# A change to a kernel

A Trainium2 kernel in raw Bass. Each change is traced through the code before it is run; then its result is given, and at the end why.

## The inputs

From the reference program:

~~~python
kernel_name = 'mk_conv_seq_d2_conv_nchw512_r2_c64233'
~~~

The reference program's inputs, by name, type and shape:

~~~text
x: float32 [8, 256, 48, 48]
L0_conv_Wk: float32 [256, 256]
L0_conv_bk: float32 [256]
L0_conv_Wq: float32 [256, 256]
L0_conv_bq: float32 [256]
L0_conv_Wv: float32 [256, 256]
L0_conv_bv: float32 [256]
L0_conv_Wp: float32 [256, 256]
L0_conv_bp: float32 [256]
L1_conv_w_qkv: float32 [768, 256]
L1_conv_w_dw: float32 [768, 1, 5, 5]
L1_conv_w_pw: float32 [96, 8, 8]
L1_conv_w_proj: float32 [256, 512]
L1_conv_bn_gamma: float32 [256]
L1_conv_bn_beta: float32 [256]
~~~

## The kernel

This version passes the check below. Parts that the changes do not touch are left out, as marked.

~~~python
from contextlib import ExitStack
import concourse.bass as bass
from concourse import mybir
from concourse.alu_op_type import AluOpType as ALU
ACT = mybir.ActivationFunctionType
F32 = mybir.dt.float32
F32R = mybir.dt.float32r
AX = mybir.AxisListType
P = 128
NIMG, C, H, W = 8, 256, 48, 48
HW = H * W
CT = C // P
CHUNK = 8 * W
NCH = HW // CHUNK
HEADS0, HD0 = 8, 32
PAIR = 2 * P
NPAIR = HW // PAIR
DIM, SCALE5, PAD = 8, 5, 2
HP, WP = H + 2 * PAD, W + 2 * PAD
NU = 6
PARTS = (1, 2, 1, 2, 0, 0)
HALVES = (0, 0, 1, 1, 0, 1)
EPS_ATT, EPS_BN = 1e-15, 1e-5
DY_PE = 3
NSH = 4
HALF = H // 2
RROWS = HALF + DY_PE - 1
DVE_TAPS = [(dy, dx) for dy in range(SCALE5) for dx in range(SCALE5) if not (dy < DY_PE and dx < NSH)]
NT = len(DVE_TAPS)
DG, AG = 10, HW // (2 * P)
DFIRST = PAD * WP - (DG * 2 * P - H * WP) // 2
assert DFIRST >= 0 and DFIRST + DG * 2 * P <= HP * WP and DFIRST + DG * 2 * P >= (PAD + H) * WP
PRODUCTS = ((0, 0, 0), (0, 1, 0), (2, 0, 1), (2, 1, 1))
SEG = (0, DG, DG + AG, 2 * DG + AG)
NTR = 2 * (DG + AG)
def slot_of(product):
    _, source, half = PRODUCTS[product]
    return 2 * source + half
def wait_count(eng, sem, value):
    if isinstance(value, int) and value <= 0:
        return
    eng.wait_ge(sem, value)
def settle(eng, value):
    return value if isinstance(value, int) else eng.snap(value)
def image_of(array, i):
    return array[i] if isinstance(i, int) else array[bass.ds(i, 1)].rearrange("o p c t -> p (o c) t")
def phase_l0(nc, dram, sem):
    with ExitStack() as ctx:
        def sb(name, shape, dtype=F32):
            return ctx.enter_context(nc.sbuf_tensor(name, shape, dtype))
        def ps(name, shape):
            return ctx.enter_context(nc.psum_tensor(name, shape, F32))
        xs = sb("xs", [P, 2, CT, HW])
        xhi = sb("xhi", [P, 2, CT, HW], F32R)
        xlo = sb("xlo", [P, 2, CT, HW], F32R)
        wkqv = sb("wkqv", [P, CT, 3 * C])
        whi = sb("whi", [P, CT, 3 * C], F32R)
        wlo = sb("wlo", [P, CT, 3 * C], F32R)
        wp = sb("wp", [P, CT, C])
        bqv = sb("bqv", [P, 2, C])
        bkp = sb("bkp", [P, 2, CT])
        ident = sb("ident0", [P, P])
        mask32 = sb("mask32", [P, P])
# ... lines 64 to 81 left out
        ep = ps("ep", [P, 2, 512])
        def ebank(n):
            return ep[:, n % 2, :].rearrange("p (t c) -> p t c", t=2)
        (w_in, w_hi, w_lo, x_in0, x_in1, x_out0, x_out1, hi_ready, lo_ready, k_filled, k_freed, nmax_ready, exp_done,
         qv_filled, v_done, q_added, e_filled, e_freed, ctx_step, ctx_masked, rk_ready, m_filled, mt_ready, mthi_ready, mtlo_ready, qnlo_ready, q_maxed,
         q_shifted, q_exp, q_summed, q_recip, q_ready, x_filled, x1_done) = (
            sem(f"l0_{n}") for n in (
                "w_in w_hi w_lo x_in0 x_in1 x_out0 x_out1 hi_ready lo_ready k_filled k_freed nmax_ready exp_done "
                "qv_filled v_done q_added e_filled e_freed ctx_step ctx_masked rk_ready m_filled mt_ready mthi_ready mtlo_ready qnlo_ready q_maxed "
                "q_shifted q_exp q_summed q_recip q_ready x_filled x1_done").split())
        x_in, x_out = (x_in0, x_in1), (x_out0, x_out1)
        NW = 6
        NE = 2 * NPAIR
        NK = CT * NCH
        PIECES = 4
        PIECE = HW // PIECES
        def piece(array, par, s):
            return array[:, par, :, s * PIECE:(s + 1) * PIECE]
        def split_input(eng, par, it):
            eng.wait_ge(x_in[1 - par], (it + 1 + par) * 16)
            return 1 - par
        block = ctx.enter_context(nc.Block())
        @block.sync
        def _(sp):
            for par in range(2):
                sp.dma_start(xs[:, par], dram["x"][par]).then_inc(x_in[par], 16)
                if par == 0:
                    for dst, name in ((wkqv, "wkqv"), (wp, "wp"), (bqv, "bqv"), (bkp, "bkp"),
                                      (ident, "ident"), (mask32, "mask32")):
                        sp.dma_start(dst[:], dram[name]).then_inc(w_in, 16)
            with sp.Fori(0, NIMG // 2 - 1) as it:
                for par in range(2):
                    written = sp.snap((2 * it + par + 1) * NPAIR)
                    stored = sp.snap((it + 1) * 16)
                    here = sp.snap(2 * it + par)
                    there = sp.snap(2 * it + par + 2)
                    sp.wait_ge(x1_done, written)
                    sp.dma_start(image_of(dram["x1"], here),
                                 xs[:, par]).then_inc(x_out[par], 16)
                    sp.wait_ge(x_out[par], stored)
                    sp.dma_start(xs[:, par], image_of(dram["x"], there)).then_inc(x_in[par], 16)
            for par in range(2):
                n = NIMG - 2 + par
                sp.wait_ge(x1_done, (n + 1) * NPAIR)
                sp.dma_start(dram["x1"][n], xs[:, par]).then_inc(x_out[par], 16)
            for par in range(2):
                sp.wait_ge(x_out[par], 16 * NIMG // 2)
# ... lines 129 to 238 left out
                    image(2 * it + par, par)
        @block.scalar
        def _(act):
            act.wait_ge(w_in, 16 * NW)
            nc.scalar.copy(whi[:], wkqv[:]).then_inc(w_hi, 1)
            def high(par, s):
                nc.scalar.copy(piece(xhi, par, s), piece(xs, par, s)).then_inc(hi_ready, 1)
            act.wait_ge(x_in[0], 16)
            for s in range(PIECES):
                high(0, s)
            def image(n, par, it, nxt):
                def exponentials(g):
                    act.wait_ge(e_filled, n * NE + g + 1)
                    wait_count(act, ctx_step, n * NPAIR + g - 1)
                    nc.scalar.copy(ekT[:, g % 2], ebank(g)).then_inc(e_freed, 1)
                def exp_q(g):
                    act.wait_ge(q_shifted, n * NPAIR + g + 1)
# ... lines 256 to 298 left out
        def _(pool):
            def image(n):
                for g in range(NPAIR):
                    pool.wait_ge(q_recip, n * NPAIR + g + 1)
                    qh = qs[:, g].rearrange("p t h d -> p (t h) d")
                    nc.gpsimd.tensor_tensor(qh, qh, qrc[:, g % 2].rearrange("p (h o) -> p h o", o=1).to_broadcast(
                        [P, 2 * HEADS0, HD0]), ALU.mult).then_inc(q_ready, 1)
            image(0)
            with pool.Fori(1, NIMG) as n:
                image(n)
        @block.vector
        def _(dve):
            dve.wait_ge(w_in, 16 * NW)
            dve.wait_ge(w_hi, 1)
            nc.vector.tensor_tensor(wlo[:], wkqv[:], whi[:].bitcast(F32), ALU.subtract).then_inc(w_lo, 1)
            def low(n, par, s):
                dve.wait_ge(hi_ready, n * PIECES + s + 1)
                nc.vector.tensor_tensor(piece(xlo, par, s), piece(xs, par, s), piece(xhi, par, s).bitcast(F32),
                                        ALU.subtract).then_inc(lo_ready, 1)
            for s in range(PIECES):
                low(0, 0, s)
            def image(n, par, nxt):
                def values(g):
                    dve.wait_ge(qv_filled, n * NPAIR + g + 1)
                    if g == 0:
                        wait_count(dve, ctx_step, n * NPAIR)
                    nc.vector.tensor_tensor(vT[:, 2 * g:2 * g + 2, :], qv[:, 2 * (g % 2):2 * (g % 2) + 2, C:2 * C],
                                            bqv[:, 1:2, :].to_broadcast([P, 2, C]), ALU.add).then_inc(v_done, 1)
                def shift_q(g):
                    if g == 0:
# ... lines 329 to 389 left out
                    image(2 * it + par, par, True)
            for par in range(2):
                image(NIMG - 2 + par, par, par == 0)
def phase_l1(nc, dram, sem, bnst):
    with ExitStack() as ctx:
        def sb(name, shape, dtype=F32):
            return ctx.enter_context(nc.sbuf_tensor(name, shape, dtype))
        def ps(name, shape):
            return ctx.enter_context(nc.psum_tensor(name, shape, F32))
        x1 = sb("x1", [P, CT, HW])
        wqkv = sb("wqkv", [P, CT, NU, P])
        wproj = sb("wproj", [P, 4, C])
        pwbd = sb("pwbd", [P, NU, P])
        dws = sb("dws", [P, NU, SCALE5 * SCALE5])
        pw4 = sb("pw4", [P, NU * 4, 32])
        dw4 = sb("dw4", [P, NU * 4, DY_PE])
        w4 = sb("w4", [P, NU * 4, DY_PE, 32])
        ident = sb("ident1", [P, P])
        mask8 = sb("mask8", [P, P])
        headsel = sb("headsel", [P, 2, 32])
        spread = sb("spread", [P, 2, 4, P], F32R)
        qpad = sb("qpad", [P, 2, HP * WP + NSH])
        rep = sb("rep", [P, 2, 4, RROWS * WP])
        acc = sb("acc", [P, 2, HW])
        kva = sb("kva", [P, 2, HW])
        q = sb("q", [P, 4, HW])
        kvT = sb("kvT", [P, 2, 2, 2, P + 1])
        vkraw = sb("vkraw", [P, 2, P + 1])
        vkm = sb("vkm", [P, 2, P])
# ... lines 419 to 426 left out
        tr = ps("tr", [P, 2, 512])
        vk = ps("vk", [P, 512])
        ao = ps("ao", [P, 512])
        (w_in, x_in, zeroed, ones_set, w4_ready, pj_filled, pj_freed, rep_in0, rep_in1, tap_done,
         cv_filled, cv_freed, tr_filled, tr_freed, vk_step, vk_freed,
         vkm_ready, dsel_ready, sa_filled, sa_freed, sb_filled, sb_freed, den_filled, den_freed, r_ready,
         bc_filled, bc_freed, q_copied, rhi_ready, rlo_ready, spread_ready, y_filled, y_freed, bn_done, y_out) = (
            sem(f"l1_{n}") for n in (
                "w_in x_in zeroed ones_set w4_ready pj_filled pj_freed rep_in0 rep_in1 tap_done "
                "cv_filled cv_freed tr_filled tr_freed vk_step vk_freed "
                "vkm_ready dsel_ready sa_filled sa_freed sb_filled sb_freed den_filled den_freed r_ready "
                "bc_filled bc_freed q_copied rhi_ready rlo_ready spread_ready y_filled y_freed bn_done y_out").split())
        rep_in = (rep_in0, rep_in1)
        NW = 10
        NDEN = NCH // 2
        Y_CHUNKS = {0: (0, 1), 2: (2, 3), 3: (4, 5)}
        def padded(b):
            return qpad[:, b, 0:HP * WP].rearrange("p (r c) -> p r c", r=HP)
        def bc_bank(j):
            return (pj if j < 2 else cv)[:, j % 2]
        def y_bank(k):
            return (tr if k % 4 < 2 else cv)[:, k % 2]
        def shares(groups):
            return [range(groups * c // NCH, groups * (c + 1) // NCH) for c in range(NCH)]
        def unit_at(i, u):
            return (i, u) if u < NU else (i + 1, u - NU)
        block = ctx.enter_context(nc.Block())
        @block.sync
        def _(sp):
            sp.dma_start(x1[:], dram["x1"][0]).then_inc(x_in, 16)
            for dst, name in ((wqkv, "wqkv"), (wproj, "wproj"), (pwbd, "pwbd"), (dws, "dws"), (pw4, "pw4"),
                              (dw4, "dw4"), (ident, "ident"), (mask8, "mask8"), (headsel, "headsel"),
                              (acc[:, 0, 0:8 * P].rearrange("p (c j h) -> p c j h", c=2, j=4), "spread")):
                sp.dma_start(dst if name == "spread" else dst[:], dram[name]).then_inc(w_in, 16)
            def image(i, nxt):
                for u in range(NU):
                    v_proj = settle(sp, i * (NU * NCH) + (u + 1) * NCH)
                    v_half = [settle(sp, (NU * i + u - 1) * NCH + 3 * (h + 1))
                              for h in range(2)]
                    if u - 2 in Y_CHUNKS and not (isinstance(i, int) and i == 0):
                        chunks = Y_CHUNKS[u - 2]
                        v_y = settle(sp, 2 * NCH * (i - 1) + 2 * (chunks[-1] + 1))
                        at = settle(sp, i - 1)
                        sp.wait_ge(y_freed, v_y)
                        store_y(at, chunks)
                    if u == NU - 1 and nxt:
                        v_x = settle(sp, i * (NU * NCH) + NU * NCH)
                        at = settle(sp, i + 1)
                        sp.wait_ge(pj_filled, v_x)
                        sp.dma_start(x1[:], image_of(dram["x1"], at)).then_inc(x_in, 16)
                    sp.wait_ge(pj_freed, v_proj)
                    for h in range(2):
                        wait_count(sp, cv_filled, v_half[h])
                        for b in range(4):
                            for s in range(NSH):
                                first = h * HALF * WP + s
                                sp.dma_start(rep[32 * s:32 * s + 32, h, b, :],
                                             qpad[32 * b:32 * b + 32, u % 2, first:first + RROWS * WP]
                                             ).then_inc(rep_in[h], 16)
            def store_y(at, chunks):
                span = slice(chunks[0] * CHUNK, (chunks[-1] + 1) * CHUNK)
                sp.dma_start(image_of(dram["y"], at)[:, :, span], q[:, 2:4, span]).then_inc(y_out, 16)
            image(0, True)
            with sp.Fori(1, NIMG - 1) as i:
                image(i, True)
            image(NIMG - 1, False)
            sp.wait_ge(y_freed, 2 * NCH * NIMG)
            store_y(NIMG - 1, range(NCH))
            sp.wait_ge(y_out, 16 * (len(Y_CHUNKS) * (NIMG - 1) + 1))
        @block.tensor
        def _(pe):
            pe.wait_ge(w_in, 16 * NW)
            pe.wait_ge(w4_ready, 1)
            pe.wait_ge(spread_ready, 1)
            def project(i, u, chunks=range(NCH)):
                if u == 0:
                    pe.wait_ge(x_in, 16 * i + 16)
                for c in chunks:
                    g = i * (NU * NCH) + u * NCH + c
                    wait_count(pe, pj_freed, g - 1)
                    if u == 2 and c == 0:
                        wait_count(pe, bc_freed, 4 * NCH * i)
                    for kc in range(CT):
                        mm = nc.tensor.matmul(pj[:, c % 2, :CHUNK], wqkv[:, kc, u, :],
                                              x1[:, kc, c * CHUNK:(c + 1) * CHUNK],
                                              start=(kc == 0), stop=(kc == CT - 1))
                    mm.then_inc(pj_filled, 1)
            def convolve(i, u, chunks=range(NCH)):
                for c in chunks:
                    half, row = c // (NCH // 2), 8 * (c % (NCH // 2))
                    if c % (NCH // 2) == 0:
                        pe.wait_ge(rep_in[half], (i * NU + u + 1) * (16 * 16))
                    wait_count(pe, cv_freed, i * (NU * NCH) + u * NCH + c - 1)
                    if u == 0 and c == 0:
                        wait_count(pe, bc_freed, 4 * NCH * i)
                    if 1 <= u <= 3 and c == 0:
                        wait_count(pe, y_freed, 2 * NCH * i - (4 if u == 3 else 8))
                    if u == 4 and c == 0:
                        wait_count(pe, y_freed, 2 * NCH * i)
                    if c == 0:
                        pe.wait_ge(tap_done, (i * NU + u + 1) * NT)
                    for b in range(4):
                        taps = rep[:, half, b, :].rearrange("p (r c) -> p r c", c=WP)
                        for dy in range(DY_PE):
                            nc.tensor.matmul(cv[32 * b:32 * b + 32, c % 2, :CHUNK], w4[:, 4 * u + b, dy, :],
                                             taps[:, row + dy:row + dy + 8, 0:W],
                                             start=(dy == 0), stop=False, skip_group_check=True)
                    mm = nc.tensor.matmul(cv[:, c % 2, :CHUNK], pwbd[:, u, :], acc[:, u % 2, c * CHUNK:(c + 1) * CHUNK],
                                          start=False, stop=True, skip_group_check=True)
                    mm.then_inc(cv_filled, 1)
# ... lines 537 to 540 left out
                def step(g):
                    pe.wait_ge(tr_freed, base + g + 1)
                    if g == 0:
                        wait_count(pe, vk_freed, i * 4 + p)
                        pe.wait_ge(ones_set, 1)
                    for t in range(2):
                        mm = nc.tensor.matmul(vk[:, 0:P + 1], kvT[:, g % 2, 0, t, 0:P], kvT[:, g % 2, 1, t, :],
                                              start=(g == 0 and t == 0), stop=(g == last and t == 1))
                    mm.then_inc(vk_step, 1)
# ... lines 550 to 570 left out
            def turn_product(i, p):
                pe.wait_ge(vkm_ready, 4 * i + p + 1)
                if p == 1:
                    pe.wait_ge(sa_freed, 4 * i + p)
                else:
                    wait_count(pe, sb_freed, 4 * i + p)
                nc.tensor.transpose(ao[:, 0:P], vkm[:, p % 2, :], ident[:]).then_inc(sa_filled, 1)
            def project_product(i, p):
                pe.wait_ge(sa_freed, 4 * i + max(p + 1, 2))
                wait_count(pe, sb_freed, 4 * i + p)
                nc.tensor.matmul(ao[:, P:P + C], vkmT[:, p % 2, :], wproj[:, slot_of(p), :],
                                 start=True, stop=True, skip_group_check=True).then_inc(sb_filled, 1)
# ... lines 583 to 636 left out
            def image(i, prev, nxt):
                for u in range(NU):
                    if u == 0 and prev:
                        attend(i - 1, True)
                    elif u == 0:
                        product(i, 0, range(DG))
                    if u in (4, 5):
                        turn_product(i, u - 2)
                    for c, groups in enumerate(shares(DG)):
                        convolve(i, u, [c])
                        if u == 2:
                            product(i, 2, groups)
                    for c, groups in enumerate(shares(AG)):
                        if u + 2 < NU or nxt:
                            project(*unit_at(i, u + 2), [c])
                        if u in (1, 4):
# ... lines 653 to 665 left out
                        project_product(i, 3)
            project(0, 0)
            project(0, 1)
            image(0, False, True)
            with pe.Fori(1, NIMG - 1) as i:
                image(i, True, True)
            image(NIMG - 1, True, False)
            attend(NIMG - 1, False)
            output(NIMG - 1, range(NCH), None)
        @block.scalar
        def _(act):
            act.wait_ge(w_in, 16 * NW)
            nc.scalar.copy(spread[:], acc[:, 0, 0:8 * P].rearrange("p (c j h) -> p c j h", c=2, j=4)
                           ).then_inc(spread_ready, 1)
            act.wait_ge(zeroed, 1)
            def project(i, u, chunks=range(NCH)):
                if chunks[0] == 0 and not (isinstance(i, int) and i == 0 and u < 2):
                    act.wait_ge(tap_done, (i * NU + u - 1) * NT)
                    for h in range(2):
                        act.wait_ge(rep_in[h], (i * NU + u - 1) * 256)
                    if u in (0, 1):
                        act.wait_ge(tr_filled, i * NTR - AG)
                    if u in (2, 3):
                        act.wait_ge(tr_filled, i * NTR + DG)
                    if u in (4, 5):
                        act.wait_ge(tr_filled, i * NTR + SEG[3])
                    if u == 0 or u == 1:
                        wait_count(act, q_copied, 2 * (i - 1) + u + 1)
                for c in chunks:
                    act.wait_ge(pj_filled, i * (NU * NCH) + u * NCH + c + 1)
                    src = pj[:, c % 2, :CHUNK]
                    dst = padded(u % 2)[:, PAD + 8 * c:PAD + 8 * c + 8, PAD:PAD + W]
                    nc.scalar.copy(dst, src.rearrange("p (r c) -> p r c", c=W)).then_inc(pj_freed, 1)
# ... lines 699 to 703 left out
            def convolve(i, u, chunks=range(NCH)):
                if chunks[0] == 0:
                    if u < 4:
                        wait_count(act, tr_filled, i * NTR + (SEG[2] if u >= 2 else 0))
                    else:
                        wait_count(act, y_out, 16 * len(Y_CHUNKS) * i)
                for c in chunks:
                    if u == 4:
                        wait_count(act, bn_done, 2 * NCH * (i - 1) + 2 * c + 2)
                    act.wait_ge(cv_filled, i * (NU * NCH) + u * NCH + c + 1)
                    span = slice(c * CHUNK, (c + 1) * CHUNK)
                    if PARTS[u] == 0:
                        dst = q[:, 2 + HALVES[u], span]
                    else:
                        dst = kva[:, PARTS[u] - 1, span]
                    nc.scalar.activation(dst, cv[:, c % 2, :CHUNK], ACT.Copy if PARTS[u] == 2 else ACT.Relu
                                         ).then_inc(cv_freed, 1)
            def product(i, p, groups):
                _, source, _ = PRODUCTS[p]
                last = (DG if source == 0 else AG) - 1
                base = i * NTR + SEG[p]
                for g in groups:
                    act.wait_ge(tr_filled, base + g + 1)
                    wait_count(act, vk_step, base + (g - 1 if g >= 2 else 0))
                    bank = tr[:, g % 2, :].rearrange("p (x t c) -> p x t c", x=2, t=2)
                    if source == 0:
                        nc.scalar.activation(kvT[:, g % 2, 0, :, 0:P], bank[:, 0], ACT.Relu)
                        nc.scalar.copy(kvT[:, g % 2, 1, :, 0:P], bank[:, 1]).then_inc(tr_freed, 1)
                    else:
                        nc.scalar.copy(kvT[:, g % 2, :, :, 0:P], bank).then_inc(tr_freed, 1)
                    if g == last:
                        act.wait_ge(vk_step, base + last + 1)
                        wait_count(act, dsel_ready, 4 * i + p - 1)
                        nc.scalar.copy(vkraw[:, p % 2, :], vk[:, 0:P + 1]).then_inc(vk_freed, 1)
            def attend(i, between):
                groups = ((0, 1), (2, 3), (4, 5, 6))
                for d in range(NDEN):
                    if between:
                        product(i + 1, 0, groups[d])
                    act.wait_ge(r_ready, i * NDEN + d + 1)
                    wait_count(act, bc_filled, 4 * NCH * i + (8 if d == 2 else 0))
                    nc.scalar.copy(rhi[:, d % 2, :], rcp[:, d * CHUNK:(d + 1) * CHUNK]).then_inc(rhi_ready, 1)
                if between:
                    product(i + 1, 0, range(groups[-1][-1] + 1, DG))
            def turn_product(i, p):
                act.wait_ge(sa_filled, 4 * i + p + 1)
                nc.scalar.copy(vkmT[:, p % 2, :], ao[:, 0:P]).then_inc(sa_freed, 1)
            def project_product(i, p):
                act.wait_ge(sb_filled, 4 * i + p + 1)
                if not (isinstance(i, int) and i == 0):
                    act.wait_ge(y_filled, 2 * NCH * i)
                nc.scalar.copy(mt[:, slot_of(p), :], ao[:, P:P + C]).then_inc(sb_freed, 1)
            def output(i, chunks):
                for c in chunks:
                    for m in range(CT):
                        act.wait_ge(y_filled, 2 * NCH * i + 2 * c + 2)
                        nc.scalar.copy(q[:, 2 + m, c * CHUNK:(c + 1) * CHUNK], y_bank(2 * c + m)[:, :CHUNK]
                                       ).then_inc(y_freed, 1)
            def image(i, prev, nxt):
                for u in range(NU):
                    if u == 0 and prev:
                        attend(i - 1, True)
                    elif u == 0:
                        product(i, 0, range(DG))
                    if u in (4, 5):
                        turn_product(i, u - 2)
                    for c, groups in enumerate(shares(DG)):
                        convolve(i, u, [c])
                        if u == 2:
                            product(i, 2, groups)
                    for c, groups in enumerate(shares(AG)):
                        if u + 2 < NU or nxt:
                            project(*unit_at(i, u + 2), [c])
                        if u in (1, 4):
# ... lines 778 to 792 left out
                        project_product(i, 3)
            project(0, 0)
            project(0, 1)
            image(0, False, True)
            with act.Fori(1, NIMG - 1) as i:
                image(i, True, True)
            image(NIMG - 1, True, False)
            attend(NIMG - 1, False)
            output(NIMG - 1, range(NCH))
        @block.gpsimd
        def _(pool):
            nc.gpsimd.memset(qpad[:], 0.0).then_inc(zeroed, 1)
            nc.gpsimd.memset(kvT[:, :, 1, :, P:P + 1], 1.0).then_inc(ones_set, 1)
            pool.wait_ge(w_in, 16 * NW)
            def image(i):
                for p in range(4):
                    pool.wait_ge(vk_freed, 4 * i + p + 1)
                    if p >= 2:
                        pool.wait_ge(sa_filled, 4 * i + p - 1)
                    else:
                        wait_count(pool, sa_filled, 4 * i)
                    nc.gpsimd.tensor_tensor(vkm[:, p % 2, :], vkraw[:, p % 2, 0:P], mask8[:], ALU.mult).then_inc(vkm_ready, 1)
                    wait_count(pool, den_filled, NDEN * i)
                    nc.gpsimd.tensor_tensor(dsel[:, slot_of(p)].rearrange("p e h -> p (e h)"),
                                            headsel[:].rearrange("p e h -> p (e h)"),
                                            vkraw[:, p % 2, P:P + 1].to_broadcast([P, 64]), ALU.mult
                                            ).then_inc(dsel_ready, 1)
            def attend(i):
                for d in range(NDEN):
                    pool.wait_ge(rhi_ready, i * NDEN + d + 1)
                    wait_count(pool, bc_filled, 4 * NCH * i + (8 if d == 2 else 0))
                    nc.gpsimd.tensor_tensor(rlo[:, d % 2, :], rcp[:, d * CHUNK:(d + 1) * CHUNK],
                                            rhi[:, d % 2, :].bitcast(F32), ALU.subtract).then_inc(rlo_ready, 1)
            image(0)
            with pool.Fori(1, NIMG) as i:
                attend(i - 1)
                image(i)
            attend(NIMG - 1)
        @block.vector
        def _(dve):
            dve.wait_ge(w_in, 16 * NW)
            dve.wait_ge(spread_ready, 1)
            nc.vector.tensor_tensor(w4[:], pw4[:].rearrange("p b (o c) -> p b o c", o=1).to_broadcast([P, NU * 4, DY_PE, 32]),
                                    dw4[:].rearrange("p b (r o) -> p b r o", o=1).to_broadcast([P, NU * 4, DY_PE, 32]),
                                    ALU.mult).then_inc(w4_ready, 1)
            def taps(i, u, between=None):
                dve.wait_ge(pj_freed, i * (NU * NCH) + (u + 1) * NCH)
                wait_count(dve, cv_filled, (i * NU + u - 1) * NCH)
                a = acc[:, u % 2].rearrange("p (r c) -> p r c", c=W)
                for k, (dy, dx) in enumerate(DVE_TAPS):
                    if between and k == NT // 3:
                        between()
                    src = padded(u % 2)[:, dy:dy + H, dx:dx + W]
                    w = dws[:, u, SCALE5 * dy + dx:SCALE5 * dy + dx + 1]
                    if k == 0:
                        op = nc.vector.tensor_scalar(a, src, w, None, ALU.mult)
                    else:
                        dve.wait_ge(tap_done, (i * NU + u) * NT + k)
                        op = nc.vector.scalar_tensor_tensor(out=a, in0=src, scalar=w, in1=a, op0=ALU.mult, op1=ALU.add)
                    op.then_inc(tap_done, 1)
# ... lines 853 to 858 left out
            def attend(i):
                reciprocals(i, 0)
                for c in range(NCH):
                    if c % 2 == 0 and c // 2 + 1 < NDEN:
                        reciprocals(i, c // 2 + 1)
                    for j in range(4):
                        k = 4 * c + j
                        dve.wait_ge(bc_filled, 4 * NCH * i + k + 1)
                        qc = q[:, j, c * CHUNK:(c + 1) * CHUNK]
                        nc.vector.tensor_tensor(qc, qc, bc_bank(j)[:, :CHUNK], ALU.mult).then_inc(bc_freed, 1)
            def statistics(i, chunks):
                for c in chunks:
                    for m in range(CT):
                        dve.wait_ge(y_freed, 2 * NCH * i + 2 * c + m + 1)
                        nc.vector.bn_stats(bnst_at(i, m, c), q[:, 2 + m, c * CHUNK:(c + 1) * CHUNK]).then_inc(bn_done, 1)
# ... lines 874 to 877 left out
            def image(i, prev):
                taps(i, 0)
                if prev:
                    attend(i - 1)
                for u in range(1, NU):
                    if prev and u - 2 in Y_CHUNKS:
                        taps(i, u, lambda: statistics(i - 1, Y_CHUNKS[u - 2]))
                    else:
                        taps(i, u)
            image(0, False)
            with dve.Fori(1, NIMG) as i:
                image(i, True)
            attend(NIMG - 1)
            statistics(NIMG - 1, range(NCH))
def phase_out(nc, dram, sem, bnst):
    with ExitStack() as ctx:
        def sb(name, shape):
            return ctx.enter_context(nc.sbuf_tensor(name, shape, F32))
        RING = 4
        yb = sb("yb", [P, RING, CT, HW])
        xb = sb("xb", [P, RING, CT, HW])
        gb = sb("gb", [P, 2, CT])
        agg = sb("agg", [P, CT, 2])
        ve = sb("ve", [P, CT])
        rt = sb("rt", [P, CT])
        r0 = sb("r0", [P, CT])
        t0 = sb("t0", [P, CT])
        sc = sb("sc", [P, CT])
        sh = sb("sh", [P, CT])
        g_in, stat, root, load0, load1, load2, load3, scaled, summed, store0, store1, store2, store3 = (
            sem(f"out_{n}") for n in
            "g_in stat root load0 load1 load2 load3 scaled summed store0 store1 store2 store3".split())
        load, store = (load0, load1, load2, load3), (store0, store1, store2, store3)
        block = ctx.enter_context(nc.Block())
        @block.sync
        def _(sp):
            sp.dma_start(gb[:], dram["gb"]).then_inc(g_in, 16)
            for n in range(NIMG):
                r = n % RING
                if n >= RING:
                    sp.wait_ge(store[r], 16 * (n // RING))
                sp.dma_start(yb[:, r], dram["y"][n]).then_inc(load[r], 16)
                sp.dma_start(xb[:, r], dram["x1"][n]).then_inc(load[r], 16)
        @block.gpsimd
        def _(pool):
            for n in range(NIMG):
                r = n % RING
                pool.wait_ge(summed, n + 1)
                pool.dma_start(dram["out"][n], yb[:, r]).then_inc(store[r], 16)
            for r in range(RING):
                pool.wait_ge(store[r], 16 * (NIMG // RING))
        @block.scalar
        def _(act):
            act.wait_ge(stat, CT + 1)
            nc.scalar.activation(rt[:], ve[:], ACT.Sqrt).then_inc(root, 1)
            act.wait_ge(stat, CT + 9)
            for n in range(NIMG):
                r = n % RING
                act.wait_ge(load[r], 32 * (n // RING + 1))
                for m in range(CT):
                    last = nc.scalar.activation(yb[:, r, m], yb[:, r, m], ACT.Identity, bias=sh[:, m:m + 1], scale=sc[:, m:m + 1])
                last.then_inc(scaled, 1)
        @block.vector
        def _(dve):
            done = [0]
            def step(op):
                done[0] += 1
                op.then_inc(stat, 1)
                dve.wait_ge(stat, done[0])
            for m in range(CT):
                step(nc.vector.bn_aggr(agg[:, m], bnst[:, m].rearrange("p i c s -> p (i c s)")))
            step(nc.vector.tensor_scalar(ve[:], agg[:, :, 1], EPS_BN, None, ALU.add))
            dve.wait_ge(root, 1)
            dve.wait_ge(g_in, 16)
            step(nc.vector.reciprocal(r0[:], rt[:]))
            step(nc.vector.tensor_tensor(t0[:], r0[:], r0[:], ALU.mult))
            step(nc.vector.tensor_tensor(t0[:], t0[:], ve[:], ALU.mult))
            step(nc.vector.tensor_scalar(t0[:], t0[:], -0.5, 1.5, ALU.mult, ALU.add))
            step(nc.vector.tensor_tensor(r0[:], r0[:], t0[:], ALU.mult))
            step(nc.vector.tensor_tensor(sc[:], r0[:], gb[:, 0], ALU.mult))
            step(nc.vector.tensor_tensor(t0[:], agg[:, :, 0], sc[:], ALU.mult))
            nc.vector.tensor_tensor(sh[:], gb[:, 1], t0[:], ALU.subtract).then_inc(stat, 1)
            for n in range(NIMG):
                r = n % RING
                dve.wait_ge(scaled, n + 1)
                nc.vector.tensor_tensor(yb[:, r], yb[:, r], xb[:, r], ALU.add).then_inc(summed, 1)
def build(nc, dram):
    with ExitStack() as ctx:
        def sem(name):
            return ctx.enter_context(nc.semaphore(name))
        bnst = ctx.enter_context(nc.sbuf_tensor("bnst", [P, CT, NIMG, NCH, 6], F32))
        phase_l0(nc, dram, sem)
        phase_l1(nc, dram, sem, bnst)
        phase_out(nc, dram, sem, bnst)
def layouts(inputs):
    import numpy as np
    a = {n: np.ascontiguousarray(v) for n, v in inputs.items()}
    def columns(v, parts):
        return v.reshape(parts, P).T
    out = {}
    out["x"] = a["x"].reshape(NIMG, CT, P, HW).transpose(0, 2, 1, 3)
    wkqv = np.concatenate([a["L0_conv_Wk"].T, a["L0_conv_Wq"].T, a["L0_conv_Wv"].T], 1)
# ... lines 980 to 994 left out
    out["pw4"] = np.tile(blocks.reshape(NU * 4, 32, 32).transpose(1, 0, 2), (NSH, 1, 1))
# ... lines 996 to 1011 left out
def kernel(**inputs):
# ... lines 1013 to 1016 left out
    arrays, dram = {}, {}
    for name, a in layouts(inputs).items():
        arrays[f"in_{name}"] = a
        dram[name] = nc.dram_tensor(f"in_{name}", a.shape, mybir.dt.from_np(a.dtype), kind="ExternalInput").ap()
    for name in ("x1", "y"):
        dram[name] = nc.dram_tensor(f"scratch_{name}", (NIMG, P, CT, HW), F32).ap()
    dram["out"] = nc.dram_tensor("out_0", (NIMG, P, CT, HW), F32, kind="ExternalOutput").ap()
# ... lines 1024 to 1028 left out
~~~

## The check

Each version is built for the chip and then run in the instruction-level simulator with its race detector on. The run must end, and the outputs must be finite and agree with the reference within bounds. A version can fail by a data race, a semaphore race, a deadlock, NaN or inf, wrong values, a read of memory that it has not written, or a refusal by the build. The simulator fills memory that was never written with NaN and refuses most reads of bytes that still belong to an earlier tile.

## Change 1, to the kernel above

~~~diff
--- before.py
+++ after.py
@@ -44,6 +44,17 @@
     return value if isinstance(value, int) else eng.snap(value)
 def image_of(array, i):
     return array[i] if isinstance(i, int) else array[bass.ds(i, 1)].rearrange("o p c t -> p (o c) t")
+def cut(array, *shapes):
+    pieces, first = [], 0
+    for shape in shapes:
+        size = 1
+        for n in shape:
+            size *= n
+        names = "abc"[:len(shape)]
+        pieces.append(array[:, first:first + size].rearrange(
+            f"p ({' '.join(names)}) -> p {' '.join(names)}", **{k: n for k, n in zip(names, shape)}))
+        first += size
+    return pieces
 def phase_l0(nc, dram, sem):
     with ExitStack() as ctx:
         def sb(name, shape, dtype=F32):
@@ -82,33 +93,34 @@
         ep = ps("ep", [P, 2, 512])
         def ebank(n):
             return ep[:, n % 2, :].rearrange("p (t c) -> p t c", t=2)
-        (w_in, w_hi, w_lo, x_in0, x_in1, x_out0, x_out1, hi_ready, lo_ready, k_filled, k_freed, nmax_ready, exp_done,
+        (w_in, wkqv_in, w_hi, w_lo, x_in0, x_in1, x_out0, x_out1, hi_ready, lo_ready, k_filled, k_freed, nmax_ready, exp_done,
          qv_filled, v_done, q_added, e_filled, e_freed, ctx_step, ctx_masked, rk_ready, m_filled, mt_ready, mthi_ready, mtlo_ready, qnlo_ready, q_maxed,
          q_shifted, q_exp, q_summed, q_recip, q_ready, x_filled, x1_done) = (
             sem(f"l0_{n}") for n in (
-                "w_in w_hi w_lo x_in0 x_in1 x_out0 x_out1 hi_ready lo_ready k_filled k_freed nmax_ready exp_done "
+                "w_in wkqv_in w_hi w_lo x_in0 x_in1 x_out0 x_out1 hi_ready lo_ready k_filled k_freed nmax_ready exp_done "
                 "qv_filled v_done q_added e_filled e_freed ctx_step ctx_masked rk_ready m_filled mt_ready mthi_ready mtlo_ready qnlo_ready q_maxed "
                 "q_shifted q_exp q_summed q_recip q_ready x_filled x1_done").split())
         x_in, x_out = (x_in0, x_in1), (x_out0, x_out1)
-        NW = 6
+        NW = 5
         NE = 2 * NPAIR
         NK = CT * NCH
         PIECES = 4
         PIECE = HW // PIECES
+        x_first = [sem(f"l0_x_first{s}") for s in range(PIECES)]
         def piece(array, par, s):
             return array[:, par, :, s * PIECE:(s + 1) * PIECE]
         def split_input(eng, par, it):
-            eng.wait_ge(x_in[1 - par], (it + 1 + par) * 16)
+            eng.wait_ge(x_in[1 - par], (it + 1) * 16)
             return 1 - par
         block = ctx.enter_context(nc.Block())
         @block.sync
         def _(sp):
-            for par in range(2):
-                sp.dma_start(xs[:, par], dram["x"][par]).then_inc(x_in[par], 16)
-                if par == 0:
-                    for dst, name in ((wkqv, "wkqv"), (wp, "wp"), (bqv, "bqv"), (bkp, "bkp"),
-                                      (ident, "ident"), (mask32, "mask32")):
-                        sp.dma_start(dst[:], dram[name]).then_inc(w_in, 16)
+            sp.dma_start(wkqv[:], dram["wkqv"]).then_inc(wkqv_in, 16)
+            for s in range(PIECES):
+                sp.dma_start(piece(xs, 0, s), dram["x"][0][:, :, s * PIECE:(s + 1) * PIECE]).then_inc(x_first[s], 16)
+            for dst, name in ((wp, "wp"), (bqv, "bqv"), (bkp, "bkp"), (ident, "ident"), (mask32, "mask32")):
+                sp.dma_start(dst[:], dram[name]).then_inc(w_in, 16)
+            sp.dma_start(xs[:, 1], dram["x"][1]).then_inc(x_in[1], 16)
             with sp.Fori(0, NIMG // 2 - 1) as it:
                 for par in range(2):
                     written = sp.snap((2 * it + par + 1) * NPAIR)
@@ -239,13 +251,14 @@
                     image(2 * it + par, par)
         @block.scalar
         def _(act):
-            act.wait_ge(w_in, 16 * NW)
+            act.wait_ge(wkqv_in, 16)
             nc.scalar.copy(whi[:], wkqv[:]).then_inc(w_hi, 1)
             def high(par, s):
                 nc.scalar.copy(piece(xhi, par, s), piece(xs, par, s)).then_inc(hi_ready, 1)
-            act.wait_ge(x_in[0], 16)
             for s in range(PIECES):
+                act.wait_ge(x_first[s], 16)
                 high(0, s)
+            act.wait_ge(w_in, 16 * NW)
             def image(n, par, it, nxt):
                 def exponentials(g):
                     act.wait_ge(e_filled, n * NE + g + 1)
@@ -308,7 +321,6 @@
                 image(n)
         @block.vector
         def _(dve):
-            dve.wait_ge(w_in, 16 * NW)
             dve.wait_ge(w_hi, 1)
             nc.vector.tensor_tensor(wlo[:], wkqv[:], whi[:].bitcast(F32), ALU.subtract).then_inc(w_lo, 1)
             def low(n, par, s):
@@ -317,6 +329,7 @@
                                         ALU.subtract).then_inc(lo_ready, 1)
             for s in range(PIECES):
                 low(0, 0, s)
+            dve.wait_ge(w_in, 16 * NW)
             def image(n, par, nxt):
                 def values(g):
                     dve.wait_ge(qv_filled, n * NPAIR + g + 1)
@@ -390,13 +403,12 @@
                     image(2 * it + par, par, True)
             for par in range(2):
                 image(NIMG - 2 + par, par, par == 0)
-def phase_l1(nc, dram, sem, bnst):
+def phase_l1(nc, dram, sem, bnst, q, x1, work, early):
     with ExitStack() as ctx:
         def sb(name, shape, dtype=F32):
             return ctx.enter_context(nc.sbuf_tensor(name, shape, dtype))
         def ps(name, shape):
             return ctx.enter_context(nc.psum_tensor(name, shape, F32))
-        x1 = sb("x1", [P, CT, HW])
         wqkv = sb("wqkv", [P, CT, NU, P])
         wproj = sb("wproj", [P, 4, C])
         pwbd = sb("pwbd", [P, NU, P])
@@ -408,11 +420,8 @@
         mask8 = sb("mask8", [P, P])
         headsel = sb("headsel", [P, 2, 32])
         spread = sb("spread", [P, 2, 4, P], F32R)
-        qpad = sb("qpad", [P, 2, HP * WP + NSH])
-        rep = sb("rep", [P, 2, 4, RROWS * WP])
+        rep, kva, qpad = cut(work, (2, 4, RROWS * WP), (2, HW), (2, HP * WP + NSH))
         acc = sb("acc", [P, 2, HW])
-        kva = sb("kva", [P, 2, HW])
-        q = sb("q", [P, 4, HW])
         kvT = sb("kvT", [P, 2, 2, 2, P + 1])
         vkraw = sb("vkraw", [P, 2, P + 1])
         vkm = sb("vkm", [P, 2, P])
@@ -427,19 +436,20 @@
         tr = ps("tr", [P, 2, 512])
         vk = ps("vk", [P, 512])
         ao = ps("ao", [P, 512])
-        (w_in, x_in, zeroed, ones_set, w4_ready, pj_filled, pj_freed, rep_in0, rep_in1, tap_done,
+        (w_in, w_first, x_in, zeroed, ones_set, w4_ready, pj_filled, pj_freed, rep_in0, rep_in1, tap_done,
          cv_filled, cv_freed, tr_filled, tr_freed, vk_step, vk_freed,
          vkm_ready, dsel_ready, sa_filled, sa_freed, sb_filled, sb_freed, den_filled, den_freed, r_ready,
          bc_filled, bc_freed, q_copied, rhi_ready, rlo_ready, spread_ready, y_filled, y_freed, bn_done, y_out) = (
             sem(f"l1_{n}") for n in (
-                "w_in x_in zeroed ones_set w4_ready pj_filled pj_freed rep_in0 rep_in1 tap_done "
+                "w_in w_first x_in zeroed ones_set w4_ready pj_filled pj_freed rep_in0 rep_in1 tap_done "
                 "cv_filled cv_freed tr_filled tr_freed vk_step vk_freed "
                 "vkm_ready dsel_ready sa_filled sa_freed sb_filled sb_freed den_filled den_freed r_ready "
                 "bc_filled bc_freed q_copied rhi_ready rlo_ready spread_ready y_filled y_freed bn_done y_out").split())
         rep_in = (rep_in0, rep_in1)
-        NW = 10
+        NFIRST, NW = 4, 6
         NDEN = NCH // 2
         Y_CHUNKS = {0: (0, 1), 2: (2, 3), 3: (4, 5)}
+        spread_raw = acc[:, 1, 0:8 * P].rearrange("p (c j h) -> p c j h", c=2, j=4)
         def padded(b):
             return qpad[:, b, 0:HP * WP].rearrange("p (r c) -> p r c", r=HP)
         def bc_bank(j):
@@ -453,11 +463,13 @@
         block = ctx.enter_context(nc.Block())
         @block.sync
         def _(sp):
+            for dst, name in ((wqkv, "wqkv"), (dws, "dws"), (pw4, "pw4"), (dw4, "dw4")):
+                sp.dma_start(dst[:], dram[name]).then_inc(w_first, 16)
             sp.dma_start(x1[:], dram["x1"][0]).then_inc(x_in, 16)
-            for dst, name in ((wqkv, "wqkv"), (wproj, "wproj"), (pwbd, "pwbd"), (dws, "dws"), (pw4, "pw4"),
-                              (dw4, "dw4"), (ident, "ident"), (mask8, "mask8"), (headsel, "headsel"),
-                              (acc[:, 0, 0:8 * P].rearrange("p (c j h) -> p c j h", c=2, j=4), "spread")):
-                sp.dma_start(dst if name == "spread" else dst[:], dram[name]).then_inc(w_in, 16)
+            sp.dma_start(spread_raw, dram["spread"]).then_inc(w_in, 16)
+            for dst, name in ((wproj, "wproj"), (pwbd, "pwbd"), (ident, "ident"), (mask8, "mask8"),
+                              (headsel, "headsel")):
+                sp.dma_start(dst[:], dram[name]).then_inc(w_in, 16)
             def image(i, nxt):
                 for u in range(NU):
                     v_proj = settle(sp, i * (NU * NCH) + (u + 1) * NCH)
@@ -490,14 +502,16 @@
             with sp.Fori(1, NIMG - 1) as i:
                 image(i, True)
             image(NIMG - 1, False)
-            sp.wait_ge(y_freed, 2 * NCH * NIMG)
-            store_y(NIMG - 1, range(NCH))
-            sp.wait_ge(y_out, 16 * (len(Y_CHUNKS) * (NIMG - 1) + 1))
+            sp.wait_ge(y_out, 16 * len(Y_CHUNKS) * (NIMG - 1))
+            sp.wait_ge(cv_filled, NIMG * NU * NCH)
+            sp.wait_ge(tr_filled, NIMG * NTR)
+            sp.wait_ge(q_copied, 2 * NIMG)
+            for n, (y, x, loaded) in enumerate(early):
+                sp.dma_start(y, dram["y"][n]).then_inc(loaded, 16)
+                sp.dma_start(x, dram["x1"][n]).then_inc(loaded, 16)
         @block.tensor
         def _(pe):
-            pe.wait_ge(w_in, 16 * NW)
-            pe.wait_ge(w4_ready, 1)
-            pe.wait_ge(spread_ready, 1)
+            pe.wait_ge(w_first, 16 * NFIRST)
             def project(i, u, chunks=range(NCH)):
                 if u == 0:
                     pe.wait_ge(x_in, 16 * i + 16)
@@ -640,12 +654,12 @@
                         attend(i - 1, True)
                     elif u == 0:
                         product(i, 0, range(DG))
-                    if u in (4, 5):
-                        turn_product(i, u - 2)
                     for c, groups in enumerate(shares(DG)):
                         convolve(i, u, [c])
                         if u == 2:
                             product(i, 2, groups)
+                    if u in (4, 5):
+                        turn_product(i, u - 2)
                     for c, groups in enumerate(shares(AG)):
                         if u + 2 < NU or nxt:
                             project(*unit_at(i, u + 2), [c])
@@ -666,6 +680,9 @@
                         project_product(i, 3)
             project(0, 0)
             project(0, 1)
+            pe.wait_ge(w_in, 16 * NW)
+            pe.wait_ge(w4_ready, 1)
+            pe.wait_ge(spread_ready, 1)
             image(0, False, True)
             with pe.Fori(1, NIMG - 1) as i:
                 image(i, True, True)
@@ -674,9 +691,6 @@
             output(NIMG - 1, range(NCH), None)
         @block.scalar
         def _(act):
-            act.wait_ge(w_in, 16 * NW)
-            nc.scalar.copy(spread[:], acc[:, 0, 0:8 * P].rearrange("p (c j h) -> p c j h", c=2, j=4)
-                           ).then_inc(spread_ready, 1)
             act.wait_ge(zeroed, 1)
             def project(i, u, chunks=range(NCH)):
                 if chunks[0] == 0 and not (isinstance(i, int) and i == 0 and u < 2):
@@ -765,12 +779,12 @@
                         attend(i - 1, True)
                     elif u == 0:
                         product(i, 0, range(DG))
-                    if u in (4, 5):
-                        turn_product(i, u - 2)
                     for c, groups in enumerate(shares(DG)):
                         convolve(i, u, [c])
                         if u == 2:
                             product(i, 2, groups)
+                    if u in (4, 5):
+                        turn_product(i, u - 2)
                     for c, groups in enumerate(shares(AG)):
                         if u + 2 < NU or nxt:
                             project(*unit_at(i, u + 2), [c])
@@ -793,6 +807,8 @@
                         project_product(i, 3)
             project(0, 0)
             project(0, 1)
+            act.wait_ge(w_in, 16 * NW)
+            nc.scalar.copy(spread[:], spread_raw).then_inc(spread_ready, 1)
             image(0, False, True)
             with act.Fori(1, NIMG - 1) as i:
                 image(i, True, True)
@@ -830,8 +846,7 @@
             attend(NIMG - 1)
         @block.vector
         def _(dve):
-            dve.wait_ge(w_in, 16 * NW)
-            dve.wait_ge(spread_ready, 1)
+            dve.wait_ge(w_first, 16 * NFIRST)
             nc.vector.tensor_tensor(w4[:], pw4[:].rearrange("p b (o c) -> p b o c", o=1).to_broadcast([P, NU * 4, DY_PE, 32]),
                                     dw4[:].rearrange("p b (r o) -> p b r o", o=1).to_broadcast([P, NU * 4, DY_PE, 32]),
                                     ALU.mult).then_inc(w4_ready, 1)
@@ -879,6 +894,8 @@
                 taps(i, 0)
                 if prev:
                     attend(i - 1)
+                if not prev:
+                    dve.wait_ge(spread_ready, 1)
                 for u in range(1, NU):
                     if prev and u - 2 in Y_CHUNKS:
                         taps(i, u, lambda: statistics(i - 1, Y_CHUNKS[u - 2]))
@@ -889,13 +906,12 @@
                 image(i, True)
             attend(NIMG - 1)
             statistics(NIMG - 1, range(NCH))
-def phase_out(nc, dram, sem, bnst):
+def phase_out(nc, dram, sem, bnst, q, x1, early):
     with ExitStack() as ctx:
         def sb(name, shape):
             return ctx.enter_context(nc.sbuf_tensor(name, shape, F32))
-        RING = 4
-        yb = sb("yb", [P, RING, CT, HW])
-        xb = sb("xb", [P, RING, CT, HW])
+        yb = sb("yb", [P, CT, HW])
+        xb = sb("xb", [P, 2, CT, HW])
         gb = sb("gb", [P, 2, CT])
         agg = sb("agg", [P, CT, 2])
         ve = sb("ve", [P, CT])
@@ -904,38 +920,41 @@
         t0 = sb("t0", [P, CT])
         sc = sb("sc", [P, CT])
         sh = sb("sh", [P, CT])
-        g_in, stat, root, load0, load1, load2, load3, scaled, summed, store0, store1, store2, store3 = (
+        g_in, stat, root, load0, load3, load4, scaled, summed, store0, store1, store2, store3, store4 = (
             sem(f"out_{n}") for n in
-            "g_in stat root load0 load1 load2 load3 scaled summed store0 store1 store2 store3".split())
-        load, store = (load0, load1, load2, load3), (store0, store1, store2, store3)
+            "g_in stat root load0 load3 load4 scaled summed store0 store1 store2 store3 store4".split())
+        buffers = ((q[:, 2:4, :], x1[:], load0), *early, (yb[:], xb[:, 0], load3), (q[:, 0:2, :], xb[:, 1], load4))
+        store = (store0, store1, store2, store3, store4)
+        NB = len(buffers)
+        order = (NIMG - 1, *range(NIMG - 1))
         block = ctx.enter_context(nc.Block())
         @block.sync
         def _(sp):
             sp.dma_start(gb[:], dram["gb"]).then_inc(g_in, 16)
-            for n in range(NIMG):
-                r = n % RING
-                if n >= RING:
-                    sp.wait_ge(store[r], 16 * (n // RING))
-                sp.dma_start(yb[:, r], dram["y"][n]).then_inc(load[r], 16)
-                sp.dma_start(xb[:, r], dram["x1"][n]).then_inc(load[r], 16)
+            for k in range(1 + len(early), NIMG):
+                y, x, loaded = buffers[k % NB]
+                if k >= NB:
+                    sp.wait_ge(store[k % NB], 16 * (k // NB))
+                sp.dma_start(y, dram["y"][order[k]]).then_inc(loaded, 16)
+                sp.dma_start(x, dram["x1"][order[k]]).then_inc(loaded, 16)
         @block.gpsimd
         def _(pool):
-            for n in range(NIMG):
-                r = n % RING
-                pool.wait_ge(summed, n + 1)
-                pool.dma_start(dram["out"][n], yb[:, r]).then_inc(store[r], 16)
-            for r in range(RING):
-                pool.wait_ge(store[r], 16 * (NIMG // RING))
+            for k in range(NIMG):
+                pool.wait_ge(summed, k + 1)
+                pool.dma_start(dram["out"][order[k]], buffers[k % NB][0]).then_inc(store[k % NB], 16)
+            for r in range(NB):
+                pool.wait_ge(store[r], 16 * len(range(r, NIMG, NB)))
         @block.scalar
         def _(act):
             act.wait_ge(stat, CT + 1)
             nc.scalar.activation(rt[:], ve[:], ACT.Sqrt).then_inc(root, 1)
             act.wait_ge(stat, CT + 9)
-            for n in range(NIMG):
-                r = n % RING
-                act.wait_ge(load[r], 32 * (n // RING + 1))
+            for k in range(NIMG):
+                y, _, loaded = buffers[k % NB]
+                if k:
+                    act.wait_ge(loaded, 32 * (k // NB + (1 if k % NB else 0)))
                 for m in range(CT):
-                    last = nc.scalar.activation(yb[:, r, m], yb[:, r, m], ACT.Identity, bias=sh[:, m:m + 1], scale=sc[:, m:m + 1])
+                    last = nc.scalar.activation(y[:, m], y[:, m], ACT.Identity, bias=sh[:, m:m + 1], scale=sc[:, m:m + 1])
                 last.then_inc(scaled, 1)
         @block.vector
         def _(dve):
@@ -957,18 +976,23 @@
             step(nc.vector.tensor_tensor(sc[:], r0[:], gb[:, 0], ALU.mult))
             step(nc.vector.tensor_tensor(t0[:], agg[:, :, 0], sc[:], ALU.mult))
             nc.vector.tensor_tensor(sh[:], gb[:, 1], t0[:], ALU.subtract).then_inc(stat, 1)
-            for n in range(NIMG):
-                r = n % RING
-                dve.wait_ge(scaled, n + 1)
-                nc.vector.tensor_tensor(yb[:, r], yb[:, r], xb[:, r], ALU.add).then_inc(summed, 1)
+            for k in range(NIMG):
+                y, x, _ = buffers[k % NB]
+                dve.wait_ge(scaled, k + 1)
+                nc.vector.tensor_tensor(y, y, x, ALU.add).then_inc(summed, 1)
 def build(nc, dram):
     with ExitStack() as ctx:
         def sem(name):
             return ctx.enter_context(nc.semaphore(name))
         bnst = ctx.enter_context(nc.sbuf_tensor("bnst", [P, CT, NIMG, NCH, 6], F32))
         phase_l0(nc, dram, sem)
-        phase_l1(nc, dram, sem, bnst)
-        phase_out(nc, dram, sem, bnst)
+        q = ctx.enter_context(nc.sbuf_tensor("q", [P, 4, HW], F32))
+        x1 = ctx.enter_context(nc.sbuf_tensor("x1", [P, CT, HW], F32))
+        work = ctx.enter_context(nc.sbuf_tensor("work", [P, 2 * 4 * RROWS * WP + 2 * HW + 2 * (HP * WP + NSH)], F32))
+        parts = cut(work, *[(CT, HW)] * 4)
+        early = ((parts[0], parts[1], sem("out_load1")), (parts[2], parts[3], sem("out_load2")))
+        phase_l1(nc, dram, sem, bnst, q, x1, work, early)
+        phase_out(nc, dram, sem, bnst, q, x1, early)
 def layouts(inputs):
     import numpy as np
     a = {n: np.ascontiguousarray(v) for n, v in inputs.items()}
~~~

### Trace

1. Hunks in order.
 - `cut` slices a flat tensor into shaped views.
 - l0: new semaphores `wkqv_in` and `x_first[0..3]`; `NW` 6 to 5; the `split_input` count changes. Sync loads `wkqv`, four pieces of `xs[:,0]`, five weights, then `xs[:,1]`.
 - l0 scalar and vector: the `w_in` waits move down, and scalar waits `wkqv_in` and `x_first[s]`.
 - l1: `q`, `x1` and `work` come from `build`; `rep`, `kva`, `qpad` are views of `work`. `w_first` (4) and `w_in` (6) replace 10. The raw spread data moves to `acc[:,1]`.
 - l1 sync end: the last y store is gone; new waits precede four early loads into `work`.
 - l1 tensor and scalar: `turn_product` moves behind the convolve loop; the weight waits and the spread copy move. Vector waits `spread_ready` before unit 1.
 - Output: five buffers, `order`, new load and store counts. `build` allocates the shared tensors.

2. l0 input counts. `x_in[0]` no longer receives the first load. With par=0 the wait is `x_in[1] >= 16(it+1)`: image 1 needs 16 and the initial load gives 16; image 7 (it=3) needs 64, and 1+3 loads give 64. With par=1 the next image is 2it+2: image 2 needs 16, the first load of the Fori; image 6 (it=2) needs 48 from three loads. No wait asks for more than arrives, and none passes one load early.

3. l0 first pieces. Source `dram["x"][0][:, :, 576s:576s+576]` and destination `piece(xs,0,s)` are both [128,2,576]. Scalar waits `x_first[s]` for 16 before `high(0, s)`. Does vector need `x_in[0]`? `low` waits `hi_ready >= s+1`, posted by the scalar copy that waited for that piece. `wlo` reads `wkqv` after `w_hi`, which follows `wkqv_in`. Each piece has its own semaphore, so a partial count of another DMA cannot satisfy a wait.

4. l0 `w_in`: five DMAs give 80 = 16*5. Scalar and vector wait it before their image bodies. Tensor's waits lie in the left-out lines 129 to 238. Whether tensor relied on `w_hi` implying all weights cannot be read; any wait written with `NW` follows the new constant.

5. Sizes of `work`. rep: 2*4*26*52 = 10816. kva: 4608. qpad: 2*2708 = 5416. The sum is 20840, the allocated width. `parts` uses 4*4608 = 18432, inside it. Overlaps: parts[0] and parts[1] lie on rep, parts[2] (9216 to 13824) on rep and kva, parts[3] (13824 to 18432) on kva and qpad. Each view steps one row in dim 0 and stays inside the row.

6. Space. l1 holds the same bytes as before under other names. The output phase holds 36864 (q) + 18432 (x1) + 83360 (work) + 18432 (yb) + 36864 (xb) + 2304 (bnst) = 196256 bytes plus small tensors. The Trainium skill gives about 208 KiB usable, 212992 bytes, so more than 16 KB remains.

7. l1 weights. `w_first`: wkqv, dws, pw4, dw4 = 64. `w_in`: spread, wproj, pwbd, ident, mask8, headsel = 96. Tensor's `project(0,0)` and `project(0,1)` read only wkqv and `x1`. `convolve` reads w4 and pwbd, behind the moved waits. Vector reads pw4, dw4 and dws after `w_first`. Scalar's early projects read PSUM and write qpad after `zeroed`. Gpsimd keeps its `w_in` wait for mask8 and headsel.

8. Spread scratch. Can vector overwrite `acc[:,1,0:1024]` before scalar copies it? `taps(0,0)` writes `acc[:, 0]`. The next writer of half 1 is `taps(0,1)`, and `if not prev: dve.wait_ge(spread_ready, 1)` stands before it. Scalar's copy waits `w_in` and comes after its two projects, which need tensor's projects, which need `w_first`, `x_in` and `pj_freed`. Nothing in that chain waits for vector or for `spread_ready`, so there is no cycle.

9. The moved `turn_product` at u=4,5. Does a convolve at u=4 or 5 depend on `sa_filled` or `sa_freed`? Tensor's convolve waits `rep_in`, `cv_freed`, `bc_freed`, `y_freed`, `tap_done`. Scalar's waits `y_out`, `bn_done`, `cv_filled`. At u=4, c=5, scalar needs bn_done 12i, from the statistics inside `taps(i,5)`; that needs cv_filled (6i+4)*6 (unit 3) and the projected unit 5, both earlier. Sync's u=5 store needs `y_freed` and unit-4 `pj_freed`, again earlier. No turn is in the chain.

10. Gpsimd with later turns: p=2 needs sa_filled 4i+1, p=3 needs 4i+2, both from turns 0 and 1. The next image's p=0 needs 4i+4, after turn 3 at u=5. Scalar's close of product 3 needs dsel_ready 4i+2, from p=0 and p=1. `project_product` waits sa_freed 4i+3 for p=2; its call is not in either printed convolve loop, so it still follows the turn. Both engines move alike, so the order on `ao` is kept: the turn waits `sb_freed`, and the projection waits `sa_freed`.

11. Did the scalar lose a guard on `q[:,2:4]`? Its u=4 writes follow `y_out` 48i (stores complete), `bn_done` for that chunk and `cv_filled`, and tensor reached that convolve behind `y_freed` 12i. Nothing else was carried by the early `sa_filled`.

12. Early loads at the end of l1. y_out: three stores in each of images 1 to 7, 21*16 = 336, equal to 16*3*7. So y[0..6] are in DRAM before y[0] and y[1] are read. cv_filled 8*6*6 = 288: every convolve has ended, so every read of rep has; tensor had waited the last `tap_done` and `rep_in`, so vector's and the DMAs' reads of qpad have ended too.
 tr_filled 8*38 = 304: every transpose of products 0 to 3 has ended; the bases i*NTR+SEG[p] give 38 per image. kva is written only at u=0..3. q_copied: the project wait shows two per image, 16 in all, for the remaining qpad reader. The bodies of `copy_queries` and `token_major` are left out. The final attend and output use q, `rcp`, `rhi`, `rlo` and PSUM in the printed parts, not `work`.

13. Last image kept on chip. At image 6 sync loads x1[7] into `x1`, and no later load exists (`nxt` False). `output(7)` writes all six chunks to q[:,2:4]. order = (7,0,...,6), so k=0 uses that pair and y[7] is never read from DRAM. Tensor waited x_in 128 in `project(7,0)`, ahead of the block end.

14. Output ring, NB=5. k=0: no load wait. k=1,2: 32 on `out_load1` and `out_load2`, filled with images 0 and 1, which order[1] and order[2] name. k=3,4: 32 each. k=5: 32*(1+0) on load0, its first use, issued after store0 >= 16. k=6,7: 64, with the second pair issued after store1 and store2 reach 16. Each wait asks for the whole sum of the DMAs issued on it by then, so the two DMAs of a pair cannot fill each other's count.
 Final store counts: 2,2,2,1,1 times 16, matching the k values. The x buffer is refilled only after `summed` led to the store.

15. Crossing the block end with DMAs in flight: their targets lie in `work`, still allocated, and yb, xb and the small tensors lie elsewhere. Their semaphores come from `build` and are first waited in the output phase.

16. Weighing. Riskiest is the early load over rep, kva and qpad while l1 still computes; it is closed by `sp.wait_ge(cv_filled, NIMG * NU * NCH)`, `sp.wait_ge(tr_filled, NIMG * NTR)` and `sp.wait_ge(q_copied, 2 * NIMG)`. What stays open is only unseen code: tensor's start in l0 and the copy of queries. No fault was found in the printed lines, so the forecast is a pass.

Verdict before the run: it passes the check (chance of passing: 84 in 100).

### Result

The version passed the check.

## Why change 1 passed

A near version failed with a semaphore race:

~~~text
SemaphoreRace: Activation (I-2363) waits for semaphore $102 l0_x_first >= 16, which can be met by SP (I-53) (incremented it to 16) and also by SP (I-56) (incremented it to 64): on hardware the wait may pass after either.
~~~

From that version to this one:

~~~diff
--- before.py
+++ after.py
@@ -94,9 +94,9 @@
         def ebank(n):
             return ep[:, n % 2, :].rearrange("p (t c) -> p t c", t=2)
-        (w_in, wkqv_in, x_first, w_hi, w_lo, x_in0, x_in1, x_out0, x_out1, hi_ready, lo_ready, k_filled, k_freed, nmax_ready, exp_done,
+        (w_in, wkqv_in, w_hi, w_lo, x_in0, x_in1, x_out0, x_out1, hi_ready, lo_ready, k_filled, k_freed, nmax_ready, exp_done,
          qv_filled, v_done, q_added, e_filled, e_freed, ctx_step, ctx_masked, rk_ready, m_filled, mt_ready, mthi_ready, mtlo_ready, qnlo_ready, q_maxed,
          q_shifted, q_exp, q_summed, q_recip, q_ready, x_filled, x1_done) = (
             sem(f"l0_{n}") for n in (
-                "w_in wkqv_in x_first w_hi w_lo x_in0 x_in1 x_out0 x_out1 hi_ready lo_ready k_filled k_freed nmax_ready exp_done "
+                "w_in wkqv_in w_hi w_lo x_in0 x_in1 x_out0 x_out1 hi_ready lo_ready k_filled k_freed nmax_ready exp_done "
                 "qv_filled v_done q_added e_filled e_freed ctx_step ctx_masked rk_ready m_filled mt_ready mthi_ready mtlo_ready qnlo_ready q_maxed "
                 "q_shifted q_exp q_summed q_recip q_ready x_filled x1_done").split())
@@ -107,4 +107,5 @@
         PIECES = 4
         PIECE = HW // PIECES
+        x_first = [sem(f"l0_x_first{s}") for s in range(PIECES)]
         def piece(array, par, s):
             return array[:, par, :, s * PIECE:(s + 1) * PIECE]
@@ -117,5 +118,5 @@
             sp.dma_start(wkqv[:], dram["wkqv"]).then_inc(wkqv_in, 16)
             for s in range(PIECES):
-                sp.dma_start(piece(xs, 0, s), dram["x"][0][:, :, s * PIECE:(s + 1) * PIECE]).then_inc(x_first, 16)
+                sp.dma_start(piece(xs, 0, s), dram["x"][0][:, :, s * PIECE:(s + 1) * PIECE]).then_inc(x_first[s], 16)
             for dst, name in ((wp, "wp"), (bqv, "bqv"), (bkp, "bkp"), (ident, "ident"), (mask32, "mask32")):
                 sp.dma_start(dst[:], dram[name]).then_inc(w_in, 16)
@@ -256,5 +257,5 @@
                 nc.scalar.copy(piece(xhi, par, s), piece(xs, par, s)).then_inc(hi_ready, 1)
             for s in range(PIECES):
-                act.wait_ge(x_first, 16 * (s + 1))
+                act.wait_ge(x_first[s], 16)
                 high(0, s)
             act.wait_ge(w_in, 16 * NW)
~~~

The easiest place to break is the split first load of l0. Four DMAs go out back to back on sync, and scalar starts `high(0, s)` as each piece lands. The safe lines are `x_first = [sem(f"l0_x_first{s}") for s in range(PIECES)]`, `.then_inc(x_first[s], 16)` and `act.wait_ge(x_first[s], 16)`: a wait of 16 can then be met only by piece s.

The near version put all four loads on one `x_first` and waited `16 * (s + 1)`. The message names the first wait, `l0_x_first >= 16`, which I-53 (count to 16) or I-56 (count to 64) can meet. I-53 and I-56 are likely the first and fourth piece loads.

The deciding rule comes from the message and from the Trainium skill's DMA page. A DMA's increments come from up to 16 engines that finish independently. With several DMAs in flight on one semaphore, later ones can fill the count of an earlier one, so each in-flight slot that is waited for separately needs its own. On a chip, scalar could then copy part of `xs` before it landed (not run).

`w_in` also collects several DMAs, but every wait on it that is printed asks for the full 16 * `NW`, which no subset reaches.

The trace in hindsight. Step 3 decided it: one semaphore per piece, so another DMA's partial count cannot satisfy the wait. Step 14 applied the companion rule to the load pairs, where each wait asks for the whole sum issued.

Recounted and agreeing: 20840 elements in `work`, 196256 bytes before the small tensors, 336 on `y_out`, 304 on `tr_filled`, 128 on `x_in`, 64 on the second use of a load pair.

Steps 4, 10 and 12 leaned in part on left-out lines: tensor's waits in l0, the `project_product` calls, and `copy_queries` with `token_major`. The pass settles those for the simulator only.

To carry over. When one load is split into pieces consumed as they land, check that each piece in flight has its own semaphore; one shared by several DMAs is safe only where every increment that the wait does not count is ordered after the wait or after the increments that it counts, as where the wait asks for the full total issued.
